# Shorter kernel tail (last down phase, closing bias-adapter products, output adds) and earlier ScalarE evacuation of the first product in each quarter

A Trainium2 kernel in raw Bass, reviewed for correctness before it was run.

## The reference

~~~python
import numpy as np
import jax
import jax.numpy as jnp
def _softmax(x, axis=-1):
    return jax.nn.softmax(x, axis=axis)
def _gelu(x):
    return jax.nn.gelu(x, approximate=True)
def _silu(x):
    return jax.nn.silu(x)
def _sigmoid(x):
    return jax.nn.sigmoid(x)
def _layernorm(x, axis=-1, eps=1e-05):
    m = jnp.mean(x, axis=axis, keepdims=True)
    v = jnp.var(x, axis=axis, keepdims=True)
    return (x - m) / jnp.sqrt(v + eps)
def _scatter_add(tgt, idx, src, axis=0):
    return tgt.at[idx].add(src)
def _segment_sum(src, seg, n):
    return jax.ops.segment_sum(src, seg, n)
kernel_name = 'mk_cond_resid_d4_seqx_r4_aca9e0'
def setup_inputs(seed: int=0):
    np.random.seed(seed)
    _w = jnp.asarray
    def _rec_inputs():
        import jax
        import jax.numpy as jnp
        _rk = jax.random.key(seed)
        x = -7.109e-05 + 0.9999 * jax.random.normal(jax.random.fold_in(_rk, 1), (64, 64, 512), jnp.float32)
        _lenS = 64 - jax.random.randint(jax.random.fold_in(_rk, 7), (64,), 0, max(1, 64 // 4) + 1, jnp.int32)
        _lenS2 = 64 - jax.random.randint(jax.random.fold_in(_rk, 8), (64,), 0, max(1, 64 // 4) + 1, jnp.int32)
        itok_B_1_198 = jax.random.randint(jax.random.fold_in(_rk, 11), (64,), 1, 199, jnp.int32)
        itok_B_0_7 = jax.random.randint(jax.random.fold_in(_rk, 12), (64,), 0, 8, jnp.int32)
        fside_8xS_0 = -0.00162727 + 0.0609077 * jax.random.normal(jax.random.fold_in(_rk, 13), (8, 64), jnp.float32)
        return (x, itok_B_1_198, itok_B_0_7, fside_8xS_0)
    x, itok_B_1_198, itok_B_0_7, fside_8xS_0 = _rec_inputs()
    def _L0_cond_setup():
        import jax, jax.numpy as jnp
        import numpy as np
        B, C, T = (128, 64, 512)
        S, D = (200, 64)
        key = jax.random.key(seed)
        k1, k2, k3 = jax.random.split(key, 3)
        x = jax.random.normal(k1, (B, C, T), dtype=jnp.float32)
        conditions = jax.random.randint(k2, (B,), 0, S, dtype=jnp.int64)
        weights = jax.random.normal(k3, (S, C, D), dtype=jnp.float32) / jnp.sqrt(jnp.float32(C))
        return {'x': x, 'conditions': conditions, 'weights': weights}
    _L0_cond_all = _L0_cond_setup()
    _L0_cond_in = {k: v for k, v in _L0_cond_all.items() if k in ('weights',)}
    del _L0_cond_all
    def _L1_cond_setup():
        import jax, jax.numpy as jnp
        import numpy as np
        B, C, D, T, N_SUBJECTS = (128, 64, 64, 512, 8)
        key = jax.random.key(seed)
        kx, ks, kw = jax.random.split(key, 3)
        x = jax.random.normal(kx, (B, C, T), dtype=jnp.float32)
        subjects = jax.random.randint(ks, (B,), 0, N_SUBJECTS, dtype=jnp.int64)
        weights = jax.random.normal(kw, (N_SUBJECTS, C, D), dtype=jnp.float32) * (1.0 / C ** 0.5)
        return {'x': x, 'subjects': subjects, 'weights': weights}
    _L1_cond_all = _L1_cond_setup()
    _L1_cond_in = {k: v for k, v in _L1_cond_all.items() if k in ('weights',)}
    del _L1_cond_all
    def _L2_cond_setup():
        import jax, jax.numpy as jnp
        import numpy as np
        B, C, T = (64, 64, 512)
        D, N = (64, 8)
        key = jax.random.key(seed)
        k_x, k_s, k_w, k_b = jax.random.split(key, 4)
        scale = 1.0 / np.sqrt(C)
        x = jax.random.normal(k_x, (B, C, T), dtype=jnp.float32)
        subjects = jax.random.randint(k_s, (B,), 0, N, dtype=jnp.int64)
        weights = jax.random.normal(k_w, (N, C, D), dtype=jnp.float32) * scale
        bias = jax.random.normal(k_b, (N, D), dtype=jnp.float32) * scale
        return {'x': x, 'subjects': subjects, 'weights': weights, 'bias': bias}
    _L2_cond_all = _L2_cond_setup()
    _L2_cond_in = {k: v for k, v in _L2_cond_all.items() if k in ('weights',)}
    del _L2_cond_all
    def _L3_cond_setup():
        import jax, jax.numpy as jnp
        import numpy as np
        def _lora_linear(x, W, A, B, adapter_indices):
            base = jnp.einsum('bsd,df->bsf', x, W)
            Ai = A[adapter_indices]
            Bi = B[adapter_indices]
            lora = jnp.einsum('bsr,brf->bsf', jnp.einsum('bsd,bdr->bsr', x, Ai), Bi)
            return base + lora
        key = jax.random.key(seed)
        ks = jax.random.split(key, 10)
        H, I, N, R = (512, 2048, 8, 16)
        B, S = (4, 512)
        std_h = 1.0 / np.sqrt(H)
        std_i = 1.0 / np.sqrt(I)
        x = jax.random.normal(ks[0], (B, S, H), dtype=jnp.float32)
        adapter_indices = jax.random.randint(ks[1], (B,), 0, N, dtype=jnp.int32)
        Wg = jax.random.normal(ks[2], (H, I), dtype=jnp.float32) * std_h
        Wu = jax.random.normal(ks[3], (H, I), dtype=jnp.float32) * std_h
        Wd = jax.random.normal(ks[4], (I, H), dtype=jnp.float32) * std_i
        Ag = jax.random.normal(ks[5], (N, H, R), dtype=jnp.float32) * std_h
        Bg = jnp.zeros((N, R, I), dtype=jnp.float32) + 0.01
        Au = jax.random.normal(ks[6], (N, H, R), dtype=jnp.float32) * std_h
        Bu = jnp.zeros((N, R, I), dtype=jnp.float32) + 0.01
        Ad = jax.random.normal(ks[7], (N, I, R), dtype=jnp.float32) * std_i
        Bd = jnp.zeros((N, R, H), dtype=jnp.float32) + 0.01
        return {'x': x, 'Wg': Wg, 'Wu': Wu, 'Wd': Wd, 'Ag': Ag, 'Bg': Bg, 'Au': Au, 'Bu': Bu, 'Ad': Ad, 'Bd': Bd, 'adapter_indices': adapter_indices}
    _L3_cond_all = _L3_cond_setup()
    _L3_cond_in = {k: v for k, v in _L3_cond_all.items() if k in ('Wg', 'Wu', 'Wd', 'Ag', 'Bg', 'Au', 'Bu', 'Ad', 'Bd')}
    del _L3_cond_all
    return {'x': x, 'itok_B_1_198': itok_B_1_198, 'itok_B_0_7': itok_B_0_7, 'fside_8xS_0': fside_8xS_0, 'L0_cond_weights': _L0_cond_in['weights'], 'L1_cond_weights': _L1_cond_in['weights'], 'L2_cond_weights': _L2_cond_in['weights'], 'L3_cond_Wg': _L3_cond_in['Wg'], 'L3_cond_Wu': _L3_cond_in['Wu'], 'L3_cond_Wd': _L3_cond_in['Wd'], 'L3_cond_Ag': _L3_cond_in['Ag'], 'L3_cond_Bg': _L3_cond_in['Bg'], 'L3_cond_Au': _L3_cond_in['Au'], 'L3_cond_Bu': _L3_cond_in['Bu'], 'L3_cond_Ad': _L3_cond_in['Ad'], 'L3_cond_Bd': _L3_cond_in['Bd']}
def reference(x, itok_B_1_198, itok_B_0_7, fside_8xS_0, L0_cond_weights, L1_cond_weights, L2_cond_weights, L3_cond_Wg, L3_cond_Wu, L3_cond_Wd, L3_cond_Ag, L3_cond_Bg, L3_cond_Au, L3_cond_Bu, L3_cond_Ad, L3_cond_Bd):
    import jax
    import jax.numpy as jnp
    def _L0_cond_ref(x, conditions, weights):
        import jax, jax.numpy as jnp
        import numpy as np
        B, C, T = (128, 64, 512)
        S, D = (200, 64)
        w = weights[conditions]
        return jnp.einsum('bct,bcd->bdt', x, w)
    def _L1_cond_ref(x, subjects, weights):
        import jax, jax.numpy as jnp
        import numpy as np
        B, C, D, T, N_SUBJECTS = (128, 64, 64, 512, 8)
        w = weights[subjects]
        out = jnp.einsum('bct,bcd->bdt', x, w)
        return out
    def _L2_cond_ref(x, subjects, weights, bias):
        import jax, jax.numpy as jnp
        import numpy as np
        B, C, T = (64, 64, 512)
        D, N = (64, 8)
        w = weights[subjects]
        b = bias[subjects]
        out = jnp.einsum('bct,bcd->bdt', x, w)
        out = out + b[:, :, None]
        return out
    def _L3_cond_ref(x, Wg, Wu, Wd, Ag, Bg, Au, Bu, Ad, Bd, adapter_indices):
        import jax, jax.numpy as jnp
        import numpy as np
        def _lora_linear(x, W, A, B, adapter_indices):
            base = jnp.einsum('bsd,df->bsf', x, W)
            Ai = A[adapter_indices]
            Bi = B[adapter_indices]
            lora = jnp.einsum('bsr,brf->bsf', jnp.einsum('bsd,bdr->bsr', x, Ai), Bi)
            return base + lora
        gate = _lora_linear(x, Wg, Ag, Bg, adapter_indices)
        up = _lora_linear(x, Wu, Au, Bu, adapter_indices)
        h = jax.nn.silu(gate) * up
        return _lora_linear(h, Wd, Ad, Bd, adapter_indices)
    x = x + _L0_cond_ref(x, itok_B_1_198, L0_cond_weights)
    x = x + _L1_cond_ref(x, itok_B_0_7, L1_cond_weights)
    x = x + _L2_cond_ref(x, itok_B_0_7, L2_cond_weights, fside_8xS_0)
    x = x + _L3_cond_ref(x, L3_cond_Wg, L3_cond_Wu, L3_cond_Wd, L3_cond_Ag, L3_cond_Bg, L3_cond_Au, L3_cond_Bu, L3_cond_Ad, L3_cond_Bd, itok_B_0_7)
    return x
_drawn_inputs = setup_inputs
def setup_inputs(seed=0):
    import zlib
    import numpy as np
    out = dict(_drawn_inputs(seed))
    spreads = {'L3_cond_Bg': (0.009999999776482582, 0.6),
     'L3_cond_Bu': (0.009999999776482582, 0.6),
     'L3_cond_Bd': (0.009999999776482582, 0.6)}
    factors = {}
    for name, (base, spread) in spreads.items():
        noise = np.random.default_rng([zlib.crc32(name.encode()), seed]).standard_normal(out[name].shape)
        drawn = base * np.exp(spread * noise) if base else spread * noise
        out[name] = jnp.asarray(drawn.astype(out[name].dtype))
    for name, factor in factors.items():
        out[name] = (out[name] * factor).astype(out[name].dtype)
    return out
~~~

## The kernel before

This version passed the check below.

Parts that the change does not touch are left out, as marked.

~~~python
from contextlib import ExitStack
import concourse.bass as bass
from concourse import mybir
F32 = mybir.dt.float32
F32R = mybir.dt.float32r
I32 = mybir.dt.int32
U32 = mybir.dt.uint32
ALU = mybir.AluOpType
ACT = mybir.ActivationFunctionType
AX = mybir.AxisListType
P = 128
SAMPLES, C, T = 64, 64, 512
ADAPTERS, RANK = 8, 16
HIDDEN = 2048
KC = T // P
BLOCKS = HIDDEN // P
PAIRS = SAMPLES // 2
QUARTERS = 4
QP = PAIRS // QUARTERS
TP = QP // 2
TOK = TP * P
SUPER = BLOCKS // 2
UNITS = BLOCKS + 1
A11, S1, A12, S2, A22_T3, S3, A22 = range(7)
S4 = A22_T3
KH = 2 * TOK
WH = 2 * P
GROUPS = ((0, 2), (2, 4), (4, 6), (6, 7))
A21 = 7
HIGH_ORDER = (A22, A21, S1, S2, S3, S4)
LOW_ORDER = (A22, A21, S1, S2, S3, S4)
TERMS = 3
SAMPLE_ROWS = TERMS * RANK
CHUNKS = 3
CHUNK_FROM = (0, 2, 5)
CHUNK_SAMPLES = (3, 4, 3)
U_FROM = (0, 3, 7)
U_SAMPLES = 10
U_COLS = U_SAMPLES * C
AD_BLOCKS = 4
AD_GROUPS = BLOCKS // AD_BLOCKS
QS = 2 * QP
AD_EIGHTHS = P // QS
AD_ROWS = P // AD_EIGHTHS
AD_COLS = AD_BLOCKS * RANK
HALVES = 4
HS = QS // HALVES
HC = HS * RANK
HALF = TOK // 2
PAIR_ORDER = (0, 4, 1, 5, 2, 6, 3, 7)
PAIRS_FROM = 3
TURNS_FROM = 5
WARM_UP = (14, 4)
SUBJECTS = 200
BW = 4 * P
PIECES = SUPER - 1
POOL_PAIRS = (2, 3)
def cond_resid_kernel(nc, x, subject, adapter, w0_rows, w1_pairs, w2_rows, bias_pairs, w_gu, w_dn, ad_rows, b_rows, bd_rows, out):
    b_table = [nc.dram_tensor(f"b_table{m}", (2 * P, BW), F32).ap() for m in range(SUPER)]
    e_table = nc.dram_tensor("e_table", (2 * ADAPTERS * C, P), F32).ap()
    ad_table = nc.dram_tensor("ad_table", (2, AD_GROUPS, P, AD_ROWS * AD_COLS), F32).ap()
    bd_table = [nc.dram_tensor(f"bd_table{g}", (P, T), F32).ap() for g in range(2)]
    xops = nc.dram_tensor("xops", (2, 7, P, KH), F32).ap()
    with ExitStack() as ctx:
        def sb(name, shape, dt=F32):
            return ctx.enter_context(nc.sbuf_tensor(name, shape, dt))
        def bank(name):
            return ctx.enter_context(nc.psum_tensor(name, [P, 512], F32))
        def sem(name):
            return ctx.enter_context(nc.semaphore(name))
# ... lines 71 to 264 left out
        ua_hi_done = sem("ua_hi_done")
        ua_done = sem("ua_done")
        sel_done = sem("sel_done")
        sel_mm = sem("sel_mm")
        u_done = sem("u_done")
        v_folded = sem("v_folded")
        v_summed = sem("v_summed")
        v_masked = sem("v_masked")
        v_hi_done = sem("v_hi_done")
        v_done = sem("v_done")
        bdown_mm = sem("bdown_mm")
        y_add = sem("y_add")
        y_kept = sem("y_kept")
        y_pool = sem("y_pool")
        block = ctx.enter_context(nc.Block())
        def unit(q, b):
            return q * UNITS + b + 1
        def phase(q, m, t):
            return q * 2 * SUPER + 2 * m + t
        def blocks_done(q, b):
            return q * BLOCKS + b + 1
        def made(q, i):
            return q * QP + i + 1
        def order(d):
            return (4, 0, 1, 2, 3) if d == QUARTERS * 2 * SUPER - 1 else (0, 1, 4, 2, 3)
        def added(d, j):
            return 5 * d + order(d).index(j) + 1
        def select_banks(q, t):
# ... lines 293 to 299 left out
        def chunk(c):
            n = CHUNK_SAMPLES[c] * C
            return slice(U_FROM[c] * C, U_FROM[c] * C + n), slice(CHUNK_FROM[c] * C, CHUNK_FROM[c] * C + n)
        def ua_order(q, t, m):
            return (((0, 0), (1, 1), (0, 1), (1, 0)) if q else ((0, 0), (0, 1), (1, 0), (1, 1))).index((t, m)) + 1
        def a21(part_of, c):
            return (wd_hi, wd_lo)[part_of][:, c, 0:TOK]
        def finish_bank(q, t, j):
            return (px, py, pz, pv)[j] if (q, t) == (QUARTERS - 1, 0) else pd[j]
        def last_out(p):
            first = 2 * (QP * (QUARTERS - 1) + p)
            return out[first:first + 2].rearrange("s c t -> (s c) t")
        def last_add(p):
            return (QUARTERS - 1) * QP + 1 + [i for i in range(QP) if i not in POOL_PAIRS].index(p)
        def units():
            for q in range(QUARTERS):
                for b in range(-1, BLOCKS):
                    yield q, b
        def down_phases(q, b):
            if b < 1:
                return []
            if b % 2:
                return [(q, b // 2, 0)] + ([(q, b // 2, 1)] if b == BLOCKS - 1 else [])
            return [(q, b // 2 - 1, 1)]
        def phases_before(q, b):
            return q * 2 * SUPER + b - 1
# ... lines 326 to 370 left out
        def _(sp):
            def load_x(q, t):
                src = x[16 * q + 8 * t:16 * q + 8 * t + 8].rearrange("(q s) c t -> (s c) q t", s=2)
                sp.dma_start(acc[:, q % 2, TP * t:TP * (t + 1), :], src).then_inc(x_in[q % 2][t], 16)
            def load_weights(n):
                b = n % UNITS - 1
# ... lines 377 to 382 left out
            def load_down(n):
                if n >= 2:
                    sp.wait_ge(dn_done, n - 1)
                sp.dma_start(wd_raw[:, n % 2, :], w_dn[n % BLOCKS]).then_inc(dn_in[n % 2], 16)
            def store_ad(q, g):
# ... lines 388 to 451 left out
            next_weights(0)
            sp.wait_ge(o_done, LOW_ORDER.index(S4) + 1)
            load_down(0)
            load_down(1)
            for g in range(1, AD_GROUPS):
                store_ad(0, g)
            for q, b in units():
# ... lines 459 to 498 left out
                if b == BLOCKS - 1 and q + 1 < QUARTERS:
                    for half in range(2):
                        sp.wait_ge(xops_out[half], TP * (q + 1) * 64)
                    for done, k in ((p1_mm, A11), (p5_mm, S1), (p6_mm, S2), (p2_mm, A12), (p7_mm, S3), (p3_mm, S4),
                                    (p4_mm, A22)):
                        sp.wait_ge(done, n)
                        for g, xo in enumerate((xo_hi, xo_lo)):
                            sp.dma_start(raw(xo[:, k, :]), xops[g, k]).then_inc(xop_in[k], 16)
                    next_weights(n)
                    load_down(blocks_done(q, b))
                    load_down(blocks_done(q, b) + 1)
                elif k is None and n and n + 2 < QUARTERS * UNITS:
                    next_weights(n)
            for p in (0, 2, 4, 6):
                if p in POOL_PAIRS:
                    sp.wait_ge(y_pool, POOL_PAIRS.index(p) + 1)
                else:
                    sp.wait_ge(y_add, last_add(p))
                sp.dma_start(last_out(p), acc[:, (QUARTERS - 1) % 2, p, :]).then_inc(y_out[(QUARTERS - 1) % 2][p // TP], 16)
            for t in range(2):
                for half in range(2):
                    sp.wait_ge(y_out[half][t], (1 + TP if half == (QUARTERS - 1) % 2 else 2) * 16)
            for k in range(PIECES - 2, PIECES):
                sp.wait_ge(*piece_out(k))
            sp.wait_ge(e_out, 2 * 16)
            sp.wait_ge(bd_out, 2 * 16)
            for i in range(2):
                sp.wait_ge(ad_out[i], ad_staged(QUARTERS - 1, AD_GROUPS - 1))
        @block.gpsimd
        def _(gp):
            chain = [0]
            def link(ins):
                chain[0] += 1
                ins.then_inc(pool_step, 1)
                gp.wait_ge(pool_step, chain[0])
            def gather_rows(dst, rows_of, rows, semaphore):
                gp.indirect_dma_start(out=dst, out_offset=None, in_=rows_of,
                                      in_offset=bass.IndirectOffsetOnAxis(ap=rows.bitcast(U32), axis=0)
# ... lines 537 to 554 left out
            def gather_bd(q, t):
                for half in range(2):
                    for g, dst in enumerate(bd_of(q, t)):
                        gather_rows(raw(dst[:, half, :]), bd_table[g],
                                    idx_d[:, 4 * q + 2 * t + half:4 * q + 2 * t + half + 1], bd_got[t])
            def low(dst, src_raw, src_hi):
                return gp.tensor_tensor(dst, src_raw, src_hi, ALU.subtract)
            gp.iota(p_int[:, 0:1], [[0, 1]], base=0, channel_multiplier=1).then_inc(consts, 1)
# ... lines 563 to 585 left out
            gather_b(0, 0, 1)
            gp.wait_ge(o_done, LOW_ORDER.index(S1) + 1)
            gp.wait_ge(o_s3_sum, TP)
            for g in range(1, AD_GROUPS):
                gather_ad(0, g)
            gp.wait_ge(e_out, 2 * 16)
            def down_low(n):
                gp.wait_ge(dn_hi_done, n + 1)
                low(wd_lo[:, n % 2, :], wd_raw[:, n % 2, :], wd_hi[:, n % 2, :]).then_inc(dn_done, 1)
            def ad_low(q, m):
                gp.wait_ge(ad_hi_done, q * SUPER + m + 1)
                low(ad_part(1), ad_new(m), ad_part(0)).then_inc(ad_done, 1)
            def h_low(q, b, t):
                gp.wait_ge(h_hi_done[t], blocks_done(q, b))
                low(h_lo[:, t, b % 2, :], (g1 if t else g0)[:, :], h_hi[:, t, b % 2, :]).then_inc(h_lo_done[t], 1)
            for q, b in units():
                n = unit(q, b)
                if b == -1:
                    if q:
                        gp.wait_ge(bdown_mm, (q - 1) * QP + TP)
                        gather_bd(q - 1, 1)
                    continue
# ... lines 608 to 632 left out
                if b == BLOCKS - 2 and q + 1 == QUARTERS:
                    gp.wait_ge(bdown_mm, q * QP)
                    gather_bd(q, 0)
                j = parts_at(q, b)
# ... lines 637 to 650 left out
                if b == BLOCKS - 3 and q + 1 < QUARTERS:
                    for half in range(2):
                        gp.wait_ge(xops_out[half], TP * (q + 1) * 64)
                    for g in range(2):
                        gather_ad(q + 1, g)
                if b == BLOCKS - 1 and q + 1 < QUARTERS:
                    if q == 0:
                        gp.wait_ge(bd_out, 2 * 16)
                    else:
                        gp.wait_ge(bdown_mm, q * QP)
                    gp.wait_ge(xops_out[0], TP * (q + 1) * 64)
                    gather_bd(q, 0)
                elif b == BLOCKS - 1:
                    gp.wait_ge(p4_mm, n)
                    gather_bd(q, 1)
            for i, p in enumerate(POOL_PAIRS):
                gp.wait_ge(y_kept, i + 1)
                gp.wait_ge(down_add, added(phase(QUARTERS - 1, SUPER - 1, 0), p))
                dst = acc[:, (QUARTERS - 1) % 2, p, :]
                gp.tensor_tensor(dst, (g0, g1)[i][:, :], dst, ALU.add).then_inc(y_pool, 1)
        @block.scalar
        def _(act):
            def copy(dst, src):
                return act.activation(dst, src, ACT.Copy)
            def weights_high(n, g):
                lo, hi = GROUPS[g]
                act.wait_ge(t_done, 4 * (n - 1) + (1, 3, 2, 4)[g])
                src = w_raw[:, :, g, :] if g < 3 else w_raw[:, 1:2, 3, :]
                copy(wg_hi[:, lo:hi, :], src).then_inc(w_hi_done[g], 1)
            def down_high(n):
                act.wait_ge(dn_in[n % 2], (n // 2 + 1) * 16)
                copy(wd_hi[:, n % 2, :], wd_raw[:, n % 2, :]).then_inc(dn_hi_done, 1)
            def ad_high(q, m):
                act.wait_ge(ad_in, (q * AD_GROUPS + 2 * m // AD_BLOCKS + 1) * 16)
                copy(ad_part(0), ad_new(m)).then_inc(ad_hi_done, 1)
            def b_high(k):
                slots, _ = piece(k)
                act.wait_ge(*piece_in(k))
                copy(part(st_hi[:, slots, :]), st_lo[:, slots, :]).then_inc(b_hi_done, 1)
            def add_bias(dst, psum, pair):
                return act.activation(dst, psum, ACT.Identity, bias=bias[:, pair:pair + 1])
            act.dma_start(ints[:, 1, :], adapter.partition_broadcast(P)).then_inc(ints_in, 16)
# ... lines 693 to 695 left out
            act.wait_ge(bias_mm, 1)
            copy(bias[:, :], py[:, 0:PAIRS]).then_inc(bias_done, 1)
            act.wait_ge(raw_in, 16)
            for g in range(4):
                copy(wg_hi[:, 2 * g, :], w_raw[:, 0, g, :]).then_inc(w_hi_done[g], 1)
            act.wait_ge(bias_done, 1)
            for t in range(2):
                for p in range(TP * t, TP * (t + 1)):
                    act.wait_ge(o_layer_mm, p + 1)
                    add_bias(acc[:, 0, p, :], layer_banks[p][:, :], p).then_inc(o_layer_a, 1)
                for j in range(TP):
                    act.wait_ge(o_turn, TP * t + j + 1)
                    if t == 0:
                        copy(xo_hi[:, A11:A12 + 1:2, :].rearrange("p k (c n) -> p k c n", c=2)[:, :, :, j * P:(j + 1) * P],
                             pd[j][:, :].rearrange("p (k c n) -> p k c n", k=2, c=2)).then_inc(o_a1_hi, 1)
                    else:
                        copy(acc[:, 1, :, j * P:(j + 1) * P].rearrange("p (k c) n -> p k c n", c=2)[:, 0:4:3],
# ... lines 713 to 715 left out
            def keep_s1(n):
                act.wait_ge(p1_mm, n)
                copy(g0[:, :], px[:, :]).then_inc(s1_kept, 1)
            def keep_s5(n):
                act.wait_ge(p5_mm, n)
                copy(up1[:, :], py[:, :]).then_inc(s5_kept, 1)
            def keep_s2(n):
                act.wait_ge(p6_mm, n)
                copy(up0[:, :], px[:, :]).then_inc(s2_kept, 1)
            def sum_high(k, summed):
                act.wait_ge(summed, 2 if k == S1 else TP)
                copy(xo_hi[:, k, :], s_raw[k]).then_inc(o_hi, 1)
            def v_lower(q, t):
                act.wait_ge(down_add, added(phase(q, SUPER - 1, t), 4))
                act.wait_ge(v_summed, 2 * (2 * q + t))
                for cols, home in v_fold():
                    copy(home, vacc[HC:P, t, cols]).then_inc(v_folded, 1)
            def v_high(q, t):
                act.wait_ge(v_masked, 2 * q + t + 1)
                if q:
                    act.wait_ge(bdown_mm, (q - 1) * QP + TP * (t + 1))
                copy(v[0:HC, t, :], vacc[0:HC, t, :]).then_inc(v_hi_done, 1)
            def ua_high(q, t, m):
                src = ((g0, up0), (g1, up1))[t][m]
# ... lines 740 to 742 left out
                else:
                    act.wait_ge(down_mm, 5 * (phase(q - 1, SUPER - 1, t) + 1))
                    if (t, m) == (0, 0):
                        act.wait_ge(c11_done, unit(q, -1))
# ... lines 747 to 750 left out
                    else:
                        act.wait_ge(u3_done, unit(q, -1))
                copy(h_hi[:, t, m, :], src[:, :]).then_inc(ua_hi_done, 1)
            act.wait_ge(o_a2_kept, TP)
            copy(xo_hi[:, A22, :], a2_raw[1]).then_inc(o_hi, 1)
            copy(wd_hi[:, :, 0:TOK], a2_raw[0].rearrange("p (c n) -> p c n", c=2)).then_inc(o_hi, 1)
            ua_high(0, 0, 0)
            sum_high(S1, o_s1_sum)
# ... lines 759 to 761 left out
            act.wait_ge(bd_in, 16)
            copy(bd_raw()[1], bd_raw()[0]).then_inc(bd_hi_done, 1)
            sum_high(S3, o_s3_sum)
            sum_high(S4, o_s4_sum)
# ... lines 766 to 773 left out
            for q, b in units():
# ... lines 775 to 778 left out
                if b % 2 and b > 1:
                    B = q * BLOCKS + b - 1
                    d = phase(q, b // 2 - 1, 1)
                    act.wait_ge(down_half, d + 1)
                    down_high(B)
                    act.wait_ge(down_mm, 5 * (d + 1))
                    down_high(B + 1)
                    ad_high(q, b // 2)
                if b == -1:
                    v_lower(q - 1, 0)
                    v_high(q - 1, 0)
                    v_lower(q - 1, 1)
                if b == 0 and q:
                    act.wait_ge(ua_done, 4 * q + 4)
                elif b:
                    act.wait_ge(h_lo_done[0], blocks_done(q, b - 1))
                if n != 2:
                    keep_s1(n)
                if b == 1:
                    if q:
                        act.wait_ge(down_mm, 5 * (phase(q - 1, SUPER - 1, 1) + 1))
                    down_high(q * BLOCKS)
                if b:
                    act.wait_ge(h_done[1], blocks_done(q, b - 1))
                if n == 1:
                    act.wait_ge(bd_done, 1)
                keep_s5(n)
                if b == 1:
                    down_high(q * BLOCKS + 1)
                if b > 1 and not last:
                    weights_high(n + 1, 0)
                if b:
                    act.wait_ge(h_done[0], blocks_done(q, b - 1))
                keep_s2(n)
                if b == 1:
                    ad_high(q, 0)
                if n == 1:
                    act.wait_ge(sel_mm, 1)
                    for s in range(2 * TP):
                        ins = act.activation(sel[:, :, s * SAMPLE_ROWS:(s + 1) * SAMPLE_ROWS], pattern[:, :, :], ACT.Copy,
                                             scale=onehot[:, 2 * TP + s:2 * TP + s + 1])
                    ins.then_inc(sel_done, 1)
                if b == -1:
                    ua_high(q, 0, 0)
                    ua_high(q, 1, 1)
                    ua_high(q, 0, 1)
                    act.wait_ge(p4_mm, n)
                    act.wait_ge(h_lo_done[1], blocks_done(q, -1))
                    copy(g1[:, :], px[:, :]).then_inc(c21_kept, 1)
                    ua_high(q, 1, 0)
                    for g in range(3):
# ... lines 830 to 834 left out
                if j is not None:
                    act.wait_ge(turn_mm, turns(q, j))
                    if turns(q, j) > 1:
                        for half in range(2):
                            act.wait_ge(xops_out[half], (turns(q, j) - 1) * 64)
                    if (q, j) == (0, 0):
                        for k in range(PIECES - 2, PIECES):
# ... lines 842 to 846 left out
                    copy(st_a21, pd[3][:, 0:WH])
                    copy(st_lo[:, A22, :], pd[3][:, WH:2 * WH]).then_inc(turn_kept, 1)
                if piece_at(q, b) is not None and b:
                    b_high(piece_at(q, b))
                j = parts_at(q, b)
                if j is not None:
                    act.wait_ge(turn_summed, turns(q, j))
                    copy(st_hi_of(0), st_lo[:, 0:4, :]).then_inc(turn_hi, 1)
                    copy(st_hi_of(4), st_lo[:, 4:7, :]).then_inc(turn_hi, 1)
                if b > 1:
                    act.wait_ge(p2_mm, n)
                    if not last:
                        weights_high(n + 1, 1)
                act.wait_ge(c11_done, n)
                act.activation(g0[:, :], g0[:, :], ACT.Silu).then_inc(silu0_done, 1)
                if n == 1:
                    weights_high(n + 1, 0)
                    weights_high(n + 1, 1)
                i = pair_at(q, b)
                if i is not None:
                    pair = PAIR_ORDER[i]
                    act.wait_ge(layer_mm, made(q, i))
                    add_bias(acc[:, (q + 1) % 2, pair, :], pd[0][:, :], (q + 1) * QP + pair).then_inc(layer_add, 1)
                def keep_c21():
                    act.wait_ge(p4_mm, n)
                    if b:
                        act.wait_ge(h_lo_done[1], blocks_done(q, b - 1))
                    elif q:
                        act.wait_ge(ua_done, 4 * q + 4)
                    act.activation(g1[:, :], px[:, :], ACT.Silu).then_inc(c21_kept, 1)
                if (q, b) == (0, 0):
                    keep_c21()
                act.wait_ge(p3_mm, n)
                if not last and b > 1:
                    weights_high(n + 1, 2)
                act.wait_ge(h_done[0], blocks_done(q, b))
                if b < 2:
                    act.wait_ge(sel_mm, 2 * q + 1)
                else:
                    act.wait_ge(down_mm, 5 * (phase(q, b // 2 - 1, 0) + 1))
                copy(h_hi[:, 0, b % 2, :], g0[:, :]).then_inc(h_hi_done[0], 1)
                if b <= 1 and n > 1:
                    act.wait_ge(p2_mm, n)
                    weights_high(n + 1, 0)
                    weights_high(n + 1, 1)
                if (q, b) != (0, 0):
                    keep_c21()
                if b <= 1:
                    weights_high(n + 1, 2)
                if not last:
                    weights_high(n + 1, 3)
                if n == 1:
                    act.wait_ge(h_lo_done[0], 1)
                    keep_s1(n + 1)
                act.wait_ge(h_done[1], blocks_done(q, b))
                if b < 2:
                    act.wait_ge(sel_mm, 2 * q + 2)
                elif b % 2 == 0:
                    act.wait_ge(down_half, phase(q, b // 2 - 1, 1) + 1)
                else:
                    act.wait_ge(down_mm, 5 * (phase(q, b // 2 - 1, 1) + 1))
                copy(h_hi[:, 1, b % 2, :], g1[:, :]).then_inc(h_hi_done[1], 1)
                if (q, b) == (0, 0):
                    b_high(piece_at(q, b))
            for t in range(2):
                v_lower(QUARTERS - 1, t)
                v_high(QUARTERS - 1, t)
            for i, p in enumerate(POOL_PAIRS):
                act.wait_ge(bdown_mm, (QUARTERS - 1) * QP + p + 1)
                copy((g0, g1)[i][:, :], finish_bank(QUARTERS - 1, 0, p)[:, :]).then_inc(y_kept, 1)
            for p in (1, 3, 5, 7):
                if p in POOL_PAIRS:
                    act.wait_ge(y_pool, POOL_PAIRS.index(p) + 1)
                else:
                    act.wait_ge(y_add, last_add(p))
                act.dma_start(last_out(p), acc[:, (QUARTERS - 1) % 2, p, :]).then_inc(y_out[(QUARTERS - 1) % 2][p // TP], 16)
        @block.vector
        def _(dve):
            chain = [0]
            def link(ins):
                chain[0] += 1
                ins.then_inc(dve_step, 1)
                dve.wait_ge(dve_step, chain[0])
            def gather_numbers():
                dve.tensor_copy(p_f[:, 1:2], p_int[:, 2:3])
                link(dve.tensor_copy(p_f[:, 4:5], p_int[:, 5:6]))
                dve.tensor_scalar(p_f[:, 5:6], p_f[:, 4:5], float(SUBJECTS * C), p_f[:, 1:2], ALU.mult, ALU.add)
# ... lines 934 to 1216 left out
            for q, b in units():
# ... lines 1218 to 1251 left out
                if b == 0:
# ... lines 1253 to 1266 left out
                    if not q:
                        dve.wait_ge(h_hi_done[0], 1)
                        dve.tensor_tensor(h_lo[:, 0, 0, :], g0[:, :], h_hi[:, 0, 0, :], ALU.subtract
                                          ).then_inc(h_lo_done[0], 1)
                    weights_low(n + 1, 1)
                    gate1()
# ... lines 1273 to 1305 left out
                    sums(n + 1)
                    weights_low(n + 1, 0)
                c22()
                if late:
                    weights_low(n + 1, 1)
                if not last:
                    weights_low(n + 1, 2)
                gate1()
                if not last:
                    weights_low(n + 1, 3)
                for phase_at in down_phases(q, b):
                    add_down(*phase_at)
                    if last:
                        v_low(q, phase_at[2])
                if b == BLOCKS - 1 and q + 1 < QUARTERS:
                    selectors(q + 1, 0)
            finish(QUARTERS - 1, 0, [j for j in range(TP) if j not in POOL_PAIRS])
            finish(QUARTERS - 1, 1)
        @block.tensor
        def _(pe):
            def split_product(psum, w_parts, x_parts, start=True, stop=True, more=False):
                for i, (wi, xi) in enumerate(((0, 0), (0, 1), (1, 0))):
                    ins = pe.matmul(psum, w_parts[wi], x_parts[xi], start=(start and i == 0),
                                    stop=(stop and i == 2), skip_group_check=more)
                return ins
            def product(psum, k, start, stop):
                for c in range(2):
                    ws, xs = slice(c * P, (c + 1) * P), slice(c * TOK, (c + 1) * TOK)
                    ins = split_product(psum[:, :], [w[:, k, ws] for w in (wg_hi, wg_lo)],
                                        [s[:, k, xs] for s in (xo_hi, xo_lo)],
                                        start=(start and c == 0), stop=(stop and c == 1), more=not start)
                return ins
            def lora(psum, b, m, t, start=False):
                for c in range(CHUNKS):
                    first = (b % 2) * 2 * P + m * P
# ... lines 1341 to 1347 left out
            def turn(par, t, j, psum):
                for c in range(KC):
                    ins = pe.transpose(psum[:, c * P:(c + 1) * P], acc[:, par, TP * t + j, c * P:(c + 1) * P],
                                       ident[:, :])
                return ins
            def tokens_ready(q, k):
                if q:
                    pe.wait_ge(xop_in[k], q * 2 * 16)
                elif k in (A11, A12):
                    pe.wait_ge(o_a1_done, 1)
                else:
                    pe.wait_ge(o_done, LOW_ORDER.index(k) + 1)
            def down(q, m, t, layer=0, turned=0, finished=0):
                d = phase(q, m, t)
                for half in range(2):
                    pe.wait_ge(h_lo_done[t], q * BLOCKS + 2 * m + half + 1)
                    pe.wait_ge(dn_done, q * BLOCKS + 2 * m + half + 1)
                    for r, j in enumerate(order(d)):
                        if half == 0 and d:
                            pe.wait_ge(down_add, added(d - 1, j))
                        if half == 0 and j == 0 and layer:
                            pe.wait_ge(layer_add, layer)
                        if half == 0 and j in (1, 3) and turned:
                            pe.wait_ge(turn_kept, turned)
                        if half == 0 and j < 4 and finished:
                            pe.wait_ge(y_add, finished - TP + j + 1)
                        hs = [s[:, t, half, :] for s in (h_hi, h_lo)]
                        if j == 4:
                            if half == 0:
                                pe.wait_ge(ad_done, q * SUPER + m + 1)
                            for a in range(2):
                                tok = slice(a * HALF, (a + 1) * HALF)
                                pe.matmul(pv[:, tok], ad[:, half, 2 * t + a, :, :].rearrange("p g n -> p (g n)"),
                                          hs[0][:, tok], start=(half == 0 and a == 0), stop=True,
                                          skip_group_check=True)
                                ins = pe.matmul(pv[0:HC, tok], ad[:, half, 2 * t + a, 0, :], hs[1][:, tok],
                                                start=False, stop=True, skip_group_check=True)
                        else:
                            ins = split_product(pd[j][:, :], [s[:, j * P:(j + 1) * P] for s in hs],
                                                [w[:, half, 0:T] for w in (wd_hi, wd_lo)],
                                                start=(half == 0), stop=(half == 1))
                        if half:
                            ins.then_inc(down_mm, 1)
                        elif r == 4:
                            ins.then_inc(down_half, 1)
            def select(q, t):
                pe.wait_ge(ua_done, 4 * q + max(ua_order(q, t, m) for m in range(2)))
                pe.wait_ge(sel_done, 2 * q + t + 1)
                for c in range(CHUNKS):
# ... lines 1397 to 1401 left out
                ins.then_inc(sel_mm, 1)
            def finish(q, t):
                pe.wait_ge(v_done, 2 * q + t + 1)
                pe.wait_ge(bd_got[t], (q + 1) * 4 * 16)
                for j in range(TP):
                    cols = slice(j * P, (j + 1) * P)
                    if t and q + 1 < QUARTERS:
                        pe.wait_ge(y_add, q * QP + j + 1)
                    elif q + 1 == QUARTERS and j == TP - 1 and not t:
                        pe.wait_ge(down_add, added(phase(q, SUPER - 1, 1), 4))
                    more = t == 1 and q + 1 == QUARTERS
                    for i, w in enumerate(bd_of(q, t)):
                        ins = pe.matmul(finish_bank(q, t, j)[:, :], v[:, t, cols], w[:, j // 2, :],
                                        start=(i == 0 and not more), stop=(i == 1), skip_group_check=more)
                    ins.then_inc(bdown_mm, 1)
            pe.wait_ge(consts, 5)
            warm_up(WARM_UP[0])
# ... lines 1419 to 1424 left out
            pe.wait_ge(eq_done, 1)
            pe.matmul(py[:, 0:PAIRS], bias_src, eq_row, start=True, stop=True).then_inc(bias_mm, 1)
            warm_up(WARM_UP[1])
            pe.wait_ge(oe_add, 1)
# ... lines 1429 to 1456 left out
            for j in range(TP):
                pe.wait_ge(o_layer_a, j + 1)
                turn(0, 0, j, pd[j]).then_inc(o_turn, 1)
            o_layers(1)
            for j in range(TP):
# ... lines 1462 to 1486 left out
            for q, b in units():
# ... lines 1488 to 1521 left out
                if i is not None:
                    pe.wait_ge(e_got[i % 2], (made(q, i) + 1) // 2 * 32)
                    pe.wait_ge(down_add, 5 * phases_before(q, b))
                    pe.matmul(pd[2][:, 0:P], ea_one[:, i % 2, :], eb_one[:, i % 2, :], start=True, stop=True
                              ).then_inc(e_mm, 1)
                if adapters:
                    pe.wait_ge(c22_done, blocks_done(q - 1, BLOCKS - 1))
                elif n == 1:
                    pe.wait_ge(ua_done, ua_order(0, 1, 0))
                elif b:
                    pe.wait_ge(c22_done, blocks_done(q, b - 1))
                else:
                    pe.wait_ge(u_done, 6 * q + 2)
# ... lines 1535 to 1537 left out
                if not adapters:
                    pe.wait_ge(b_got_in[0], (q * SUPER + b // 2 + 1) * CHUNKS * 16)
                    pe.wait_ge(u_done, 6 * q + 3)
                    ins = lora(pz, b, 0, 0)
# ... lines 1542 to 1544 left out
                if fresh:
                    tokens_ready(q, S3)
                product(px, S3, False, True).then_inc(p7_mm, 1)
                if i is not None:
                    if i < 2:
                        pe.wait_ge(x_in[(q + 1) % 2][i], ((q + 1) // 2 + 1) * 16)
                    pe.wait_ge(f_done, made(q, i))
                    pe.matmul(pd[0][:, :], f_one[:, :], acc[:, (q + 1) % 2, PAIR_ORDER[i], :],
                              start=True, stop=True).then_inc(layer_mm, 1)
                if b == 0:
                    if q:
                        pe.wait_ge(y_add, (q - 1) * QP + TP)
                    else:
                        pe.wait_ge(u_done, 3)
# ... lines 1559 to 1566 left out
                def lora22():
                    pe.wait_ge(c11_done, n)
                    pe.wait_ge(b_got_in[1], (q * SUPER + b // 2 + 1) * CHUNKS * 16)
                    pe.wait_ge(u_done, 6 * q + 6)
                    lora(pz, b, 1, 1, start=True).then_inc(lora22_mm, 1)
                if not adapters and n > 1:
                    lora22()
# ... lines 1574 to 1586 left out
                if adapters:
                    pe.wait_ge(down_add, 5 * q * 2 * SUPER)
                    finish(q - 1, 0)
                    pe.wait_ge(c11_done, n)
                    pe.wait_ge(c12_done, n)
                    select(q, 0)
                if b == 0 and q:
                    pe.wait_ge(u_done, 6 * q + 6)
                    finish(q - 1, 1)
                if b == 1 and not q:
                    pe.wait_ge(u_done, 6)
                for at in down_phases(q, b):
                    down(*at, layer=made(q, i) if i is not None else 0,
                         turned=turns(q, j) if j is not None else 0,
                         finished=q * QP if b == 1 else 0)
            finish(QUARTERS - 1, 0)
            finish(QUARTERS - 1, 1)
def kernel(x, itok_B_1_198, itok_B_0_7, fside_8xS_0, L0_cond_weights, L1_cond_weights, L2_cond_weights,
           L3_cond_Wg, L3_cond_Wu, L3_cond_Wd, L3_cond_Ag, L3_cond_Bg, L3_cond_Au, L3_cond_Bu,
           L3_cond_Ad, L3_cond_Bd):
    import numpy as np
    import concourse.bacc as bacc
    from concourse.bass_utils import run_bass_kernel_spmd
    def a(v):
        return np.asarray(v)
    def by_half(w):
        w = w.reshape(-1, 2, 2, P, P)
        return w.transpose(0, 1, 3, 2, 4).reshape(-1, 2, P, 2 * P)
# ... lines 1615 to 1652 left out
    t = {name: nc.dram_tensor(name, v.shape, mybir.dt.from_np(v.dtype), kind="ExternalInput").ap()
         for name, v in arrays.items()}
    out = nc.dram_tensor("out", (SAMPLES, C, T), F32, kind="ExternalOutput").ap()
# ... lines 1656 to 1660 left out
~~~

## The change

The tail is rearranged so that the last down phase runs its adapter products first. The first half of the closing products is issued between the token groups of that phase, so VectorE can add those pairs while TensorE finishes the rest. The detour of two output pairs through ScalarE and GpSimd is removed, and VectorE makes every final add. On ScalarE, the first product of block 1 is copied out at the end of block 0 in every quarter instead of only the first, and one weight split in the first quarter moves behind a PSUM evacuation.

~~~diff
--- before.py
+++ after.py
@@ -53,9 +53,8 @@
 WARM_UP = (14, 4)
 SUBJECTS = 200
 BW = 4 * P
 PIECES = SUPER - 1
-POOL_PAIRS = (2, 3)
 def cond_resid_kernel(nc, x, subject, adapter, w0_rows, w1_pairs, w2_rows, bias_pairs, w_gu, w_dn, ad_rows, b_rows, bd_rows, out):
     b_table = [nc.dram_tensor(f"b_table{m}", (2 * P, BW), F32).ap() for m in range(SUPER)]
     e_table = nc.dram_tensor("e_table", (2 * ADAPTERS * C, P), F32).ap()
     ad_table = nc.dram_tensor("ad_table", (2, AD_GROUPS, P, AD_ROWS * AD_COLS), F32).ap()
@@ -273,10 +272,8 @@
         v_hi_done = sem("v_hi_done")
         v_done = sem("v_done")
         bdown_mm = sem("bdown_mm")
         y_add = sem("y_add")
-        y_kept = sem("y_kept")
-        y_pool = sem("y_pool")
         block = ctx.enter_context(nc.Block())
         def unit(q, b):
             return q * UNITS + b + 1
         def phase(q, m, t):
@@ -308,10 +305,8 @@
             return (px, py, pz, pv)[j] if (q, t) == (QUARTERS - 1, 0) else pd[j]
         def last_out(p):
             first = 2 * (QP * (QUARTERS - 1) + p)
             return out[first:first + 2].rearrange("s c t -> (s c) t")
-        def last_add(p):
-            return (QUARTERS - 1) * QP + 1 + [i for i in range(QP) if i not in POOL_PAIRS].index(p)
         def units():
             for q in range(QUARTERS):
                 for b in range(-1, BLOCKS):
                     yield q, b
@@ -509,12 +504,9 @@
                     load_down(blocks_done(q, b) + 1)
                 elif k is None and n and n + 2 < QUARTERS * UNITS:
                     next_weights(n)
             for p in (0, 2, 4, 6):
-                if p in POOL_PAIRS:
-                    sp.wait_ge(y_pool, POOL_PAIRS.index(p) + 1)
-                else:
-                    sp.wait_ge(y_add, last_add(p))
+                sp.wait_ge(y_add, (QUARTERS - 1) * QP + p + 1)
                 sp.dma_start(last_out(p), acc[:, (QUARTERS - 1) % 2, p, :]).then_inc(y_out[(QUARTERS - 1) % 2][p // TP], 16)
             for t in range(2):
                 for half in range(2):
                     sp.wait_ge(y_out[half][t], (1 + TP if half == (QUARTERS - 1) % 2 else 2) * 16)
@@ -662,13 +654,8 @@
                     gather_bd(q, 0)
                 elif b == BLOCKS - 1:
                     gp.wait_ge(p4_mm, n)
                     gather_bd(q, 1)
-            for i, p in enumerate(POOL_PAIRS):
-                gp.wait_ge(y_kept, i + 1)
-                gp.wait_ge(down_add, added(phase(QUARTERS - 1, SUPER - 1, 0), p))
-                dst = acc[:, (QUARTERS - 1) % 2, p, :]
-                gp.tensor_tensor(dst, (g0, g1)[i][:, :], dst, ALU.add).then_inc(y_pool, 1)
         @block.scalar
         def _(act):
             def copy(dst, src):
                 return act.activation(dst, src, ACT.Copy)
@@ -791,9 +778,9 @@
                 if b == 0 and q:
                     act.wait_ge(ua_done, 4 * q + 4)
                 elif b:
                     act.wait_ge(h_lo_done[0], blocks_done(q, b - 1))
-                if n != 2:
+                if b != 1:
                     keep_s1(n)
                 if b == 1:
                     if q:
                         act.wait_ge(down_mm, 5 * (phase(q - 1, SUPER - 1, 1) + 1))
@@ -804,13 +791,15 @@
                     act.wait_ge(bd_done, 1)
                 keep_s5(n)
                 if b == 1:
                     down_high(q * BLOCKS + 1)
-                if b > 1 and not last:
+                if b > 1 and n != 3 and not last:
                     weights_high(n + 1, 0)
                 if b:
                     act.wait_ge(h_done[0], blocks_done(q, b - 1))
                 keep_s2(n)
+                if n == 3:
+                    weights_high(n + 1, 0)
                 if b == 1:
                     ad_high(q, 0)
                 if n == 1:
                     act.wait_ge(sel_mm, 1)
@@ -894,10 +883,10 @@
                 if b <= 1:
                     weights_high(n + 1, 2)
                 if not last:
                     weights_high(n + 1, 3)
-                if n == 1:
-                    act.wait_ge(h_lo_done[0], 1)
+                if b == 0:
+                    act.wait_ge(h_lo_done[0], blocks_done(q, 0))
                     keep_s1(n + 1)
                 act.wait_ge(h_done[1], blocks_done(q, b))
                 if b < 2:
                     act.wait_ge(sel_mm, 2 * q + 2)
@@ -910,16 +899,10 @@
                     b_high(piece_at(q, b))
             for t in range(2):
                 v_lower(QUARTERS - 1, t)
                 v_high(QUARTERS - 1, t)
-            for i, p in enumerate(POOL_PAIRS):
-                act.wait_ge(bdown_mm, (QUARTERS - 1) * QP + p + 1)
-                copy((g0, g1)[i][:, :], finish_bank(QUARTERS - 1, 0, p)[:, :]).then_inc(y_kept, 1)
             for p in (1, 3, 5, 7):
-                if p in POOL_PAIRS:
-                    act.wait_ge(y_pool, POOL_PAIRS.index(p) + 1)
-                else:
-                    act.wait_ge(y_add, last_add(p))
+                act.wait_ge(y_add, (QUARTERS - 1) * QP + p + 1)
                 act.dma_start(last_out(p), acc[:, (QUARTERS - 1) % 2, p, :]).then_inc(y_out[(QUARTERS - 1) % 2][p // TP], 16)
         @block.vector
         def _(dve):
             chain = [0]
@@ -1314,13 +1297,14 @@
                 if not last:
                     weights_low(n + 1, 3)
                 for phase_at in down_phases(q, b):
                     add_down(*phase_at)
+                    if last and phase_at[2]:
+                        finish(q, 0)
                     if last:
                         v_low(q, phase_at[2])
                 if b == BLOCKS - 1 and q + 1 < QUARTERS:
                     selectors(q + 1, 0)
-            finish(QUARTERS - 1, 0, [j for j in range(TP) if j not in POOL_PAIRS])
             finish(QUARTERS - 1, 1)
         @block.tensor
         def _(pe):
             def split_product(psum, w_parts, x_parts, start=True, stop=True, more=False):
@@ -1356,8 +1340,33 @@
                 elif k in (A11, A12):
                     pe.wait_ge(o_a1_done, 1)
                 else:
                     pe.wait_ge(o_done, LOW_ORDER.index(k) + 1)
+            def adapters_down(t, half):
+                hs = [s[:, t, half, :] for s in (h_hi, h_lo)]
+                for a in range(2):
+                    tok = slice(a * HALF, (a + 1) * HALF)
+                    pe.matmul(pv[:, tok], ad[:, half, 2 * t + a, :, :].rearrange("p g n -> p (g n)"),
+                              hs[0][:, tok], start=(half == 0 and a == 0), stop=True, skip_group_check=True)
+                    ins = pe.matmul(pv[0:HC, tok], ad[:, half, 2 * t + a, 0, :], hs[1][:, tok],
+                                    start=False, stop=True, skip_group_check=True)
+                return ins
+            def last_down():
+                q, m, t = QUARTERS - 1, SUPER - 1, 1
+                d = phase(q, m, t)
+                pe.wait_ge(h_lo_done[t], q * BLOCKS + 2 * m + 2)
+                pe.wait_ge(ad_done, q * SUPER + m + 1)
+                pe.wait_ge(down_add, added(d - 1, 4))
+                adapters_down(t, 0)
+                adapters_down(t, 1).then_inc(down_mm, 1)
+                pe.wait_ge(dn_done, q * BLOCKS + 2 * m + 2)
+                for j in range(TP):
+                    pe.wait_ge(down_add, added(d - 1, j))
+                    for half in range(2):
+                        split_product(pd[j][:, :], [s[:, t, half, j * P:(j + 1) * P] for s in (h_hi, h_lo)],
+                                      [w[:, half, 0:T] for w in (wd_hi, wd_lo)], start=(half == 0), stop=(half == 1))
+                    if j == 1:
+                        finish(q, 0)
             def down(q, m, t, layer=0, turned=0, finished=0):
                 d = phase(q, m, t)
                 for half in range(2):
                     pe.wait_ge(h_lo_done[t], q * BLOCKS + 2 * m + half + 1)
@@ -1374,15 +1383,9 @@
                         hs = [s[:, t, half, :] for s in (h_hi, h_lo)]
                         if j == 4:
                             if half == 0:
                                 pe.wait_ge(ad_done, q * SUPER + m + 1)
-                            for a in range(2):
-                                tok = slice(a * HALF, (a + 1) * HALF)
-                                pe.matmul(pv[:, tok], ad[:, half, 2 * t + a, :, :].rearrange("p g n -> p (g n)"),
-                                          hs[0][:, tok], start=(half == 0 and a == 0), stop=True,
-                                          skip_group_check=True)
-                                ins = pe.matmul(pv[0:HC, tok], ad[:, half, 2 * t + a, 0, :], hs[1][:, tok],
-                                                start=False, stop=True, skip_group_check=True)
+                            ins = adapters_down(t, half)
                         else:
                             ins = split_product(pd[j][:, :], [s[:, j * P:(j + 1) * P] for s in hs],
                                                 [w[:, half, 0:T] for w in (wd_hi, wd_lo)],
                                                 start=(half == 0), stop=(half == 1))
@@ -1595,12 +1598,14 @@
                     finish(q - 1, 1)
                 if b == 1 and not q:
                     pe.wait_ge(u_done, 6)
                 for at in down_phases(q, b):
+                    if at == (QUARTERS - 1, SUPER - 1, 1):
+                        last_down()
+                        continue
                     down(*at, layer=made(q, i) if i is not None else 0,
                          turned=turns(q, j) if j is not None else 0,
                          finished=q * QP if b == 1 else 0)
-            finish(QUARTERS - 1, 0)
             finish(QUARTERS - 1, 1)
 def kernel(x, itok_B_1_198, itok_B_0_7, fside_8xS_0, L0_cond_weights, L1_cond_weights, L2_cond_weights,
            L3_cond_Wg, L3_cond_Wu, L3_cond_Wd, L3_cond_Ag, L3_cond_Bg, L3_cond_Au, L3_cond_Bu,
            L3_cond_Ad, L3_cond_Bd):
~~~

## The check

The check is the build for the chip, then a run in the instruction-level simulator with its race detector on. The run must end, and the outputs must be finite and agree with the reference within bounds. The ways it can end:

A. it passes
B. a data race: two accesses to the same memory (SBUF, PSUM or DRAM) that nothing orders, a PSUM bank conflict among them
C. a semaphore race: a wait that different increments can meet, or an increment or clear that is not ordered with a wait and can change what the wait sees
D. deadlock or hang: instructions wait on each other for ever, whether the build finds the cycle, the simulator stops, or the run times out
E. NaN or inf turns up in an output or on the way
F. wrong values: finite, but they differ from the reference by more than the check allows
G. a read of memory that was never written or still holds another tile's data, or an access out of bounds
H. the build refuses the kernel: no space, an operand or instruction that the hardware rules do not allow, or a check of the builder such as low-precision accumulation
I. the chip stops the program with an error

## The review, before the run

**Counts on `down_mm` in the last phase.** `down` gives five increments per phase. `last_down` gives one, on `adapters_down(t, 1).then_inc(down_mm, 1)`, so the final value is 5·63+1 = 316.
- `order(63)` puts j=4 first, so `added(63, 4)` is also 316.
- The four `pd[j]` results need no increment. PE `finish(3, 1)` accumulates onto them with `more`, and `bdown_mm` publishes the sum. The old version did the same, so the unseen `add_down` must already skip those banks, or they would have been counted twice.
- The visible ScalarE waits on `down_mm` and `down_half` reach at most phase(3,6,1) = 61, so the missing `down_half` increment starves none of them.

**Cycles in the tail.** VectorE runs add_down(3,7,0), v_low(3,0), add_down(3,7,1), finish(3,0), v_low(3,1), finish(3,1).
- PE `finish(3, 0)` needs `v_done` 7, `bd_got[0]` 256, and for `pv` `down_add` 316. All come from work ahead of VectorE's new finish call.
- PE `finish(3, 1)` needs `v_done` 8, which follows VectorE's finish(3,0). That needs `bdown_mm` 28, issued before j=2 and j=3. There is no cycle.

**Banks.**
- `px`, `py` and `pz` are overwritten earlier than before, but `last_down` first waits `h_lo_done[1]` ≥ 64. That lies behind the last c21 copy, c22 and gate1.
- `pv` is guarded by `added(62, 4)` before the adapters and by 316 before the finish.
- Each `pd[j]` is guarded by `added(d - 1, j)`.
- `adapters_down` keeps the same start flag and order within `pv`. The pd groups now open and close one bank at a time.

**Reuse after 316.** Half 0 of j=0..3 now runs after the increment that frees VectorE and ScalarE. A writer into `h_hi`, `h_lo` or `wd` released by 316 would race. The ones released are the v fold, mask and split, which write `ea_one`, `eb_one`, `vacc` and `v`, not those buffers. No later block exists to overwrite them.

**`acc` read after write for pairs 2 and 3.** Before `finish(3, 0)`, PE has waited directly only for `down_add` of j=0, 1 and 4. The remaining order comes from `v_done` 7, since v_low(3,0) follows all of add_down(3,7,0) on VectorE. `gather_numbers` already relies on a later completion covering an earlier instruction of the same engine.

**Output counts.** `y_add` reaches 24, then 25–28 and 29–32. Both storers wait for 24+p+1, and VectorE is the sole incrementer. The `y_out` totals are unchanged.

**`keep_s1(n + 1)` at b == 0, now also for q > 0.** Each unit still gets one `s1_kept`, in order.
- `g0` is free after `h_lo_done[0]` ≥ blocks_done(q,0), and `px` after `keep_c21` earlier in the same unit.
- The only ScalarE work now behind this wait is the `h_hi[:, 1, ...]` copy. A hang needs h_lo[0] or p1 of the next unit to depend on `h_hi_done[1]` of this block.
- Before p1, PE needs u_done, v_done, bd_got and new weights. The weight splits on ScalarE are already issued. v_high(q-1,1) must already precede, because the old keep_s1 also waited on this p1.
- For q > 0, GpSimd makes h_lo[0]. It must do so before its t=1 subtraction, and that order is in unseen lines.

**The n == 3 move.** `weights_high(4, 0)` still follows p5_mm 3, so A11 and S1 are free. `h_done[0]` ≥ 2 was already met in the preceding unit, and p6 of unit 3 needs no weights of unit 4.

**Names and numerics.** Every visible use of `POOL_PAIRS`, `y_kept`, `y_pool` and `last_add` is gone. VectorE's `finish` already had a two-argument call. The products and the final sums are the same.

Least trusted place: `keep_s1(n + 1)` for q > 0, because GpSimd's order in block 0 is not visible.

A 0.80, B 0.06, C 0.02, D 0.07, E 0.01, F 0.02, G 0.01, H 0.01, I 0.00

Forecast: A.

## The result

The version passed the check. It also gave the right result on a Trainium2 chip.

## Why

No fault turned up, and no run with a part left out is shown. The account below is therefore read from the code, with the pass behind it. The slips named are all "not run".

**The single increment of the last phase.** The phases 0 to 62 give five increments of `down_mm` each, which is 315. `adapters_down(t, 1).then_inc(down_mm, 1)` brings it to 316. `order(63)` returns `(4, 0, 1, 2, 3)`, so `added(63, 4)` is 5·63+0+1 = 316, the value that `v_lower(3, 1)` and the last bank of `finish(3, 0)` wait for on `down_add`. If `order(63)` put 4 anywhere but first, `added(63, 4)` would exceed 316, and these waits would ask for more than the first add of that phase gives.

**The closing order of TensorE and VectorE.** On TensorE the order is the adapter products, token groups j = 0 and 1, `finish(q, 0)`, token groups j = 2 and 3, then `finish(3, 1)`. On VectorE it is add_down(3,7,0), v_low(3,0), add_down(3,7,1), finish(3,0), v_low(3,1), finish(3,1). What TensorE's `finish(3, 0)` needs (`v_done` 7, and `down_add` 316 for `pv`) comes from VectorE work placed before its own `finish`.

The guard is `if last and phase_at[2]:`. Without `and phase_at[2]`, VectorE would enter finish(3,0) ahead of v_low(3,0). If, as the names say, v_low raises `v_done` and VectorE's finish waits for `bdown_mm`, TensorE would then wait for `v_done` 7 from a line that VectorE has not reached, while VectorE waits for TensorE.

**The banks.** `px`, `py` and `pz` take the early closing products. `last_down` first waits for `h_lo_done[t]` ≥ 48+14+2 = 64, which lies behind the evacuation of the last block. `pv` is covered twice: by `added(62, 4)` = 313 before the adapter products, and by 316 before the finish overwrites it. Each `pd[j]` is covered by `pe.wait_ge(down_add, added(d - 1, j))`.

`finish(3, 1)` adds onto `pd[j]` with no start flag. It follows in TensorE's program order after the products whose first matmul carried `start=(half == 0)`. The early finish writes other banks, so it clears no bits in `pd`.

**The earlier copy of the first product.** Two lines had to change together. `if b != 1:` drops the copy at the start of block 1, and `if b == 0:` makes it at the end of block 0, so each unit still raises `s1_kept` once and in order. Keeping `if n != 2:` would have counted twice in quarters 1 to 3.

The wait also had to move from 1 to `blocks_done(q, 0)`, which is 1, 17, 33 and 49. With the old constant it would already be met in quarter 1, and `g0` could be overwritten while the low part of block 0 was still being read from it.

The new position puts the `h_hi[:, 1, ...]` copy behind p1 of the next unit. That copy feeds `down(q, 0, 1)`, which TensorE issues in block 2, after that p1, so this wait of TensorE does not come too soon.

**Stores.** `y_add` reaches 24 before the last quarter's adds and 32 after them. Both storers wait for `(QUARTERS - 1) * QP + p + 1`, from 25 to 32, and VectorE alone makes these adds.

**Not settled.** VectorE's `finish`, `add_down` and `v_low`, and GpSimd's order inside block 0, lie in lines left out. The pass shows that they fit, not by what margin. No timing is shown, so whether the tail became shorter is open.

## On a chip

The chip run gave the right result, so nothing failed there. In general a simulated pass leaves real engine timing open: the Trainium skill's page "PSUM — Partial Sum Buffer" says that two engines on one bank and quadrant at once raise an error instead of stalling. One correct run also does not show that every possible timing is safe; that last point rests on nothing shown.

## The review in hindsight

The forecast of a pass was right. The step that decided it was the count "5·63+1 = 316" set against "`added(63, 4)` is also 316", together with the listing of VectorE's calls in order, which closed the most likely deadlock.

The place it trusted least, `keep_s1(n + 1)` for later quarters, was a fair choice. It named exactly what moved behind the wait and what a hang would need, and the missing part, GpSimd's order in block 0, is in lines left out. The pass shows that order to be compatible.

One omission is real but small: the review checked `s1_kept` and the `g0` reuse without saying that the wait value had to grow from 1 to `blocks_done(q, 0)`. That detail is easy to get wrong. The reuse conclusion still used the right value.

## What to carry to other kernels

When work that was special to the first trip is extended to all trips, check that the skip and the early issue cover the same trips, and that each constant wait on a semaphore that grows with the trips has become a per-trip count. When one engine's closing steps are interleaved with another's, write both call orders side by side and check that each wait is met by something earlier in the other list. When a phase gives fewer increments than its fellows, recompute the final total and every wait that can reach it.
